# Attention phase: softmax-denominator additions moved to GpSimd pairs and rounds in all blocks but the last, a nine-slot probability ring, and a retimed prefetch schedule

A Trainium2 kernel in raw Bass, reviewed for correctness before it was run.

## The reference

~~~python
import numpy as np
import jax
import jax.numpy as jnp
def _softmax(x, axis=-1):
    return jax.nn.softmax(x, axis=axis)
def _gelu(x):
    return jax.nn.gelu(x, approximate=True)
def _silu(x):
    return jax.nn.silu(x)
def _sigmoid(x):
    return jax.nn.sigmoid(x)
def _layernorm(x, axis=-1, eps=1e-05):
    m = jnp.mean(x, axis=axis, keepdims=True)
    v = jnp.var(x, axis=axis, keepdims=True)
    return (x - m) / jnp.sqrt(v + eps)
def _scatter_add(tgt, idx, src, axis=0):
    return tgt.at[idx].add(src)
def _segment_sum(src, seg, n):
    return jax.ops.segment_sum(src, seg, n)
kernel_name = 'mk_cond_seq_d2_seqx_r2_2882f8'
def setup_inputs(seed: int=0):
    np.random.seed(seed)
    _w = jnp.asarray
    def _rec_inputs():
        import jax
        import jax.numpy as jnp
        _rk = jax.random.key(seed)
        x = 7.22e-05 + 1 * jax.random.normal(jax.random.fold_in(_rk, 1), (2, 2048, 512), jnp.float32)
        _lenS = 2048 - jax.random.randint(jax.random.fold_in(_rk, 7), (2,), 0, max(1, 2048 // 4) + 1, jnp.int32)
        _lenS2 = 2048 - jax.random.randint(jax.random.fold_in(_rk, 8), (2,), 0, max(1, 2048 // 4) + 1, jnp.int32)
        cond_1024 = 0.0061147 + 1.02565 * jax.random.normal(jax.random.fold_in(_rk, 11), (2, 512), jnp.float32)
        return (x, cond_1024)
    x, cond_1024 = _rec_inputs()
    def _L0_cond_setup():
        import jax, jax.numpy as jnp
        import numpy as np
        B, L, D, NH, MLP = (4, 1024, 512, 16, 2048)
        KD = D // NH
        EPS = 1e-05
        def layer_norm(x, scale=None):
            mu = jnp.mean(x, axis=-1, keepdims=True)
            var = jnp.var(x, axis=-1, keepdims=True)
            y = (x - mu) * jax.lax.rsqrt(var + EPS)
            return y * scale if scale is not None else y
        def rotary_pos_emb(x):
            dim, seq = (x.shape[-1], x.shape[-2])
            inv_freqs = 10000.0 ** (-jnp.arange(0, dim, 2, dtype=jnp.float32) / dim)
            grid = jnp.arange(seq, dtype=jnp.float32)[:, None] * inv_freqs[None, :]
            sin = jnp.repeat(jnp.sin(grid), 2, axis=-1)
            cos = jnp.repeat(jnp.cos(grid), 2, axis=-1)
            x1, x2 = (x[..., ::2], x[..., 1::2])
            xs = jnp.stack([-x2, x1], axis=-1).reshape(x.shape)
            return x * cos + xs * sin
        key = jax.random.key(seed)
        ks = jax.random.split(key, 11)
        def lin(k, fan_in, fan_out):
            return jax.random.normal(k, (fan_in, fan_out), jnp.float32) / np.sqrt(fan_in)
        return {'x': jax.random.normal(ks[0], (B, L, D), jnp.float32), 't_emb': jax.random.normal(ks[1], (B, 1, D), jnp.float32), 'w_scale': lin(ks[2], D, D), 'w_offset': lin(ks[3], D, D), 'wq': lin(ks[4], D, D), 'wk': lin(ks[5], D, D), 'wv': lin(ks[6], D, D), 'wo': lin(ks[7], D, D), 'mlp_ln_scale': jnp.ones((D,), jnp.float32), 'w1': lin(ks[8], D, MLP), 'w2': lin(ks[9], MLP, D)}
    _L0_cond_all = _L0_cond_setup()
    _L0_cond_in = {k: v for k, v in _L0_cond_all.items() if k in ('w_scale', 'w_offset', 'wq', 'wk', 'wv', 'wo', 'mlp_ln_scale', 'w1', 'w2')}
    del _L0_cond_all
    def _L1_cond_setup():
        import jax, jax.numpy as jnp
        import numpy as np
        B, S, D = (4, 2048, 512)
        H, K = (16, 64)
        DV = 512
        FINAL = H * K
        EPS_ATT = 1e-30
        EPS_LN = 1e-06
        key = jax.random.key(seed)
        ks = jax.random.split(key, 12)
        s = 0.02
        return {'inputs': jax.random.normal(ks[0], (B, S, D), jnp.float32), 'vector': jax.random.normal(ks[1], (B, DV), jnp.float32), 'attention_weights': jax.random.normal(ks[2], (D, H), jnp.float32) * s, 'temperature': jnp.ones((1, 1, H), jnp.float32), 'values': jax.random.normal(ks[3], (D, H, K), jnp.float32) * s, 'operator': jax.random.normal(ks[4], (FINAL, DV), jnp.float32) * s, 'ff1': jax.random.normal(ks[5], (DV + D, D), jnp.float32) * s, 'ff1_bias': jnp.zeros((1, 1, D), jnp.float32), 'ff2': jax.random.normal(ks[6], (D, D), jnp.float32) * s, 'ff2_bias': jnp.zeros((1, 1, D), jnp.float32), 'ln_gamma': jnp.ones((D,), jnp.float32), 'ln_beta': jnp.zeros((D,), jnp.float32)}
    _L1_cond_all = _L1_cond_setup()
    _L1_cond_in = {k: v for k, v in _L1_cond_all.items() if k in ('attention_weights', 'temperature', 'values', 'operator', 'ff1', 'ff1_bias', 'ff2', 'ff2_bias', 'ln_gamma', 'ln_beta')}
    del _L1_cond_all
    return {'x': x, 'cond_1024': cond_1024, 'L0_cond_w_scale': _L0_cond_in['w_scale'], 'L0_cond_w_offset': _L0_cond_in['w_offset'], 'L0_cond_wq': _L0_cond_in['wq'], 'L0_cond_wk': _L0_cond_in['wk'], 'L0_cond_wv': _L0_cond_in['wv'], 'L0_cond_wo': _L0_cond_in['wo'], 'L0_cond_mlp_ln_scale': _L0_cond_in['mlp_ln_scale'], 'L0_cond_w1': _L0_cond_in['w1'], 'L0_cond_w2': _L0_cond_in['w2'], 'L1_cond_attention_weights': _L1_cond_in['attention_weights'], 'L1_cond_temperature': _L1_cond_in['temperature'], 'L1_cond_values': _L1_cond_in['values'], 'L1_cond_operator': _L1_cond_in['operator'], 'L1_cond_ff1': _L1_cond_in['ff1'], 'L1_cond_ff1_bias': _L1_cond_in['ff1_bias'], 'L1_cond_ff2': _L1_cond_in['ff2'], 'L1_cond_ff2_bias': _L1_cond_in['ff2_bias'], 'L1_cond_ln_gamma': _L1_cond_in['ln_gamma'], 'L1_cond_ln_beta': _L1_cond_in['ln_beta']}
def reference(x, cond_1024, L0_cond_w_scale, L0_cond_w_offset, L0_cond_wq, L0_cond_wk, L0_cond_wv, L0_cond_wo, L0_cond_mlp_ln_scale, L0_cond_w1, L0_cond_w2, L1_cond_attention_weights, L1_cond_temperature, L1_cond_values, L1_cond_operator, L1_cond_ff1, L1_cond_ff1_bias, L1_cond_ff2, L1_cond_ff2_bias, L1_cond_ln_gamma, L1_cond_ln_beta):
    import jax
    import jax.numpy as jnp
    def _L0_cond_ref(x, t_emb, w_scale, w_offset, wq, wk, wv, wo, mlp_ln_scale, w1, w2):
        import jax, jax.numpy as jnp
        import numpy as np
        B, L, D, NH, MLP = (4, 1024, 512, 16, 2048)
        KD = D // NH
        EPS = 1e-05
        def layer_norm(x, scale=None):
            mu = jnp.mean(x, axis=-1, keepdims=True)
            var = jnp.var(x, axis=-1, keepdims=True)
            y = (x - mu) * jax.lax.rsqrt(var + EPS)
            return y * scale if scale is not None else y
        def rotary_pos_emb(x):
            dim, seq = (x.shape[-1], x.shape[-2])
            inv_freqs = 10000.0 ** (-jnp.arange(0, dim, 2, dtype=jnp.float32) / dim)
            grid = jnp.arange(seq, dtype=jnp.float32)[:, None] * inv_freqs[None, :]
            sin = jnp.repeat(jnp.sin(grid), 2, axis=-1)
            cos = jnp.repeat(jnp.cos(grid), 2, axis=-1)
            x1, x2 = (x[..., ::2], x[..., 1::2])
            xs = jnp.stack([-x2, x1], axis=-1).reshape(x.shape)
            return x * cos + xs * sin
        b, l, d = x.shape
        scale = t_emb @ w_scale
        offset = t_emb @ w_offset
        h = layer_norm(x) * scale + offset
        q = h @ wq / jnp.sqrt(jnp.asarray(d, h.dtype))
        q = q.reshape(b, l, NH, KD).transpose(0, 2, 1, 3)
        k = (h @ wk).reshape(b, l, NH, KD).transpose(0, 2, 1, 3)
        v = (h @ wv).reshape(b, l, NH, KD).transpose(0, 2, 1, 3)
        q = rotary_pos_emb(q)
        k = rotary_pos_emb(k)
        logits = jnp.einsum('bhik,bhjk->bhij', q, k)
        a = jax.nn.softmax(logits, axis=-1)
        y = jnp.einsum('bhij,bhjv->bhiv', a, v)
        y = y.transpose(0, 2, 1, 3).reshape(b, l, d)
        x = x + y @ wo
        h2 = layer_norm(x, mlp_ln_scale)
        h2 = jax.nn.gelu(h2 @ w1) @ w2
        return x + h2
    def _L1_cond_ref(inputs, vector, attention_weights, temperature, values, operator, ff1, ff1_bias, ff2, ff2_bias, ln_gamma, ln_beta):
        import jax, jax.numpy as jnp
        import numpy as np
        B, S, D = (4, 2048, 512)
        H, K = (16, 64)
        DV = 512
        FINAL = H * K
        EPS_ATT = 1e-30
        EPS_LN = 1e-06
        att = inputs @ attention_weights
        att = att - jnp.max(att, axis=1, keepdims=True)
        att = jnp.exp(att * temperature)
        v = jnp.einsum('bsi,ihk->bshk', inputs, values)
        cumv = jnp.cumsum(v, axis=1)
        counts = jnp.arange(1, S + 1, dtype=inputs.dtype)[None, :, None]
        denom = att * counts + EPS_ATT
        attn_out = att[..., None] * cumv / denom[..., None]
        attn_out = attn_out.reshape(attn_out.shape[0], S, FINAL)
        op = attn_out @ operator + vector[:, None, :]
        concat = jnp.concatenate([inputs, op], axis=-1)
        res = jax.nn.relu(concat @ ff1 + ff1_bias)
        res = res @ ff2 + ff2_bias + inputs
        mu = jnp.mean(res, axis=-1, keepdims=True)
        var = jnp.mean(jnp.square(res - mu), axis=-1, keepdims=True)
        xhat = (res - mu) * jax.lax.rsqrt(var + EPS_LN)
        return xhat * ln_gamma + ln_beta
    x = _L0_cond_ref(x, cond_1024[:, None, :], L0_cond_w_scale, L0_cond_w_offset, L0_cond_wq, L0_cond_wk, L0_cond_wv, L0_cond_wo, L0_cond_mlp_ln_scale, L0_cond_w1, L0_cond_w2)
    x = _L1_cond_ref(x, cond_1024, L1_cond_attention_weights, L1_cond_temperature, L1_cond_values, L1_cond_operator, L1_cond_ff1, L1_cond_ff1_bias, L1_cond_ff2, L1_cond_ff2_bias, L1_cond_ln_gamma, L1_cond_ln_beta)
    return x
_drawn_inputs = setup_inputs
def setup_inputs(seed=0):
    import zlib
    import numpy as np
    out = dict(_drawn_inputs(seed))
    spreads = {'L0_cond_mlp_ln_scale': (1.0, 0.2),
     'L1_cond_temperature': (1.0, 0.6),
     'L1_cond_ff1_bias': (0.0, 0.406),
     'L1_cond_ff2_bias': (0.0, 0.1),
     'L1_cond_ln_gamma': (1.0, 0.2),
     'L1_cond_ln_beta': (0.0, 0.1)}
    factors = {'L0_cond_w_scale': 2.72,
     'L0_cond_wq': 4.127,
     'L0_cond_wk': 4.14,
     'L1_cond_attention_weights': 64.0,
     'L1_cond_values': 4.354,
     'L1_cond_operator': 4.489}
    for name, (base, spread) in spreads.items():
        noise = np.random.default_rng([zlib.crc32(name.encode()), seed]).standard_normal(out[name].shape)
        drawn = base * np.exp(spread * noise) if base else spread * noise
        out[name] = jnp.asarray(drawn.astype(out[name].dtype))
    for name, factor in factors.items():
        out[name] = (out[name] * factor).astype(out[name].dtype)
    return out
~~~

## The kernel before

This version passed the check below.

Parts that the change does not touch are left out, as marked.

~~~python
from contextlib import ExitStack
import concourse.bass as bass
import numpy as np
from concourse import mybir
F32 = mybir.dt.float32
F32R = mybir.dt.float32r
ACT = mybir.ActivationFunctionType
ALU = mybir.AluOpType
AX = mybir.AxisListType
P = 128
B, L, D = 2, 2048, 512
DC = D // P
NH, KD = 16, 32
G = P // KD
NG = NH // G
MLP = 2048
MC = MLP // P
TB = 512
NB = L // TB
TT = TB // P
LT = L // P
H2, K2 = 16, 64
HK = H2 * K2
HC = HK // P
S3 = 3 * KD
HD = KD // 2
QK = 2 * NG
EPS1 = 1e-5
EPS2 = 1e-6
EPS_ATT = 1e-30
PR = 8
PE_SUMS = (8, 14)
PAIRS = (0, 3, 6, 9, 12)
POOL_FIRST = 2
POOL_ROUNDS = ((5, 0), (7, 5), (9, 3), (11, 6), (12, 11), (14, 9), (16, 15), (18, 12))
POOL_ADDS = G * len(POOL_ROUNDS)
LAST_SUMS = (8, 11, 12, 13, 14, 15)
LAST_ROUNDS = tuple(x for x in POOL_ROUNDS if x[1] not in LAST_SUMS)
K_AT = (2, 6, 10, 14, 18, 22)
V_AT = (26, 30)
LAST_AT = 5
STEPS = NB * LT
UNITS = NG * B
JOBS = G * TT
AHEAD = JOBS + 3
MAX_FROM = 5
NA = B * NB
STACK = 16 * 2 * 3
def clear(nc, sems):
    sems = list(sems)
    with nc.Block() as block:
        @block.sync
        def _(sp):
            for s in sems[0::4]:
                sp.sem_clear(s)
        @block.scalar
        def _(act):
            for s in sems[1::4]:
                act.sem_clear(s)
        @block.vector
        def _(dve):
            for s in sems[2::4]:
                dve.sem_clear(s)
        @block.gpsimd
        def _(pool):
            for s in sems[3::4]:
                pool.sem_clear(s)
def phase(nc, ctx, names):
    return {n: ctx.enter_context(nc.semaphore(n)) for n in names.split()}
def prepare(nc, c, a, t):
    with ExitStack() as ctx:
        def sb(name, shape, dt=F32):
            return ctx.enter_context(nc.sbuf_tensor(name, shape, dt))
        wh, wl = sb("qkv_hi", [P, DC, 3 * D], F32R), sb("qkv_lo", [P, DC, 3 * D], F32R)
        tab = sb("rotary", [P, 2, L])
        cond, b1 = sb("cond", [P, DC, B]), sb("b1_in", [P, DC])
        x = sb("x_in_sb", [P, 2, TT, D])
        st, mv = sb("x_stats", [P, 2, TT, 6]), sb("x_mv", [P, 2, TT, 2])
        va, sd, rs = sb("x_var", [P, 2, TT]), sb("x_sd", [P, 2, TT]), sb("x_rstd", [P, 2, TT])
        hf = sb("h_full", [P, DC, TB])
        hh, hl = sb("h_hi", [P, 2, DC, TB], F32R), sb("h_lo", [P, 2, DC, TB], F32R)
        ra, rb, rot = sb("rot_a", [P, 2, TB]), sb("rot_b", [P, 2, TB]), sb("rotated", [P, 2, TB])
        rh, rl = sb("rot_hi", [P, 4, TB]), sb("rot_lo", [P, 4, TB])
        wa, wb = rh, rl
        vst = sb("v_stage", [P, 2, NG, TT, P])
        ps = ctx.enter_context(nc.psum_tensor("ps_pre", [P, 8, 512], F32))
        raw = vst[:].rearrange("p a g j n -> p a (g j n)").rearrange("p a (f n) -> p a f n", f=DC)
        op = x[:].rearrange("p a j f -> p (a j f)").rearrange("p (k n) -> p k n", k=DC)
        ff, q1 = hf, hl[:, 0, 0, :]
        vrow = rot
        kept = vst[:, 0].rearrange("p g j n -> p (g j n)").rearrange("p (i n) -> p i n", i=4)
        pieces = [(i, slice(i * D, (i + 1) * D), slice(f, f + 2), float(D) ** -0.5 if i == 0 else 1.0)
                  for i in range(3) for f in (0, 2)]
        s = phase(nc, ctx, "pre_cond_in pre_w_in pre_ident_set pre_mem_set pre_vec_rows pre_vec_kept pre_vec_done pre_vec_out pre_tab_in0 pre_tab_in1 "
                           "pre_wq_in0 pre_wq_in1 pre_w_hi pre_w_lo pre_x_in0 pre_x_in1 pre_stats pre_aggr pre_var pre_root "
# ... lines 96 to 104 left out
        for n in range(NA):
            for kind, first, count in (("qk", n * QK, QK), ("v", n * TT, TT)):
                for i in range(count):
                    uses += [(kind, first + i)]
                    if n >= MAX_FROM:
                        uses += [("mx", early)]
                        early += 1
        uses += [("b1", 0)]
        for m in range(early, TT * AHEAD):
            uses += [("mx", m)]
            if m == TT * JOBS + TT - 1:
                uses += [("mt", 0)]
        at_use = {u: i for i, u in enumerate(uses)}
# ... lines 118 to 122 left out
        with nc.Block() as block:
# ... lines 124 to 200 left out
            def _(pe):
# ... lines 202 to 212 left out
                def turn(n, f):
# ... lines 214 to 220 left out
                    mm.then_inc(s["turned"], 1)
                def wait_product(n, i, chunk, first):
                    if n == 0 and i == 0 and chunk is not None:
                        pe.wait_ge(s["w_hi"], 2 * chunk + 2)
                    if n == 0 and i == 1 and chunk is not None:
                        pe.wait_ge(s["w_lo"], 2 * chunk + 2)
                    if first and i == 0:
                        pe.wait_ge(s["hi"], DC * (n + 1))
                    if first and i == 2:
                        pe.wait_ge(s["lo"], DC * (n + 1))
                def project(n, i):
# ... lines 232 to 240 left out
                def values(n, j):
                    number = n * TT + j
                    wait_bank("v", number)
                    for m, (w, h) in enumerate(((wh, hh), (wl, hh), (wh, hl))):
                        wait_product(n, m, 2 if j == 0 else None, False)
                        for f in range(DC):
                            mm = nc.tensor.matmul(bank("v", number), h[:, n % 2, f, j * P:(j + 1) * P],
# ... lines 248 to 267 left out
                def maxima(m):
                    j, key = m // TT, m % TT
                    h, rows = j // TT % G, slice(j % TT * P, (j % TT + 1) * P)
                    if j % TT == 0 and key == 0 and j < JOBS:
                        pe.wait_ge(s[f"head_in{h}"], 16 * 6)
                    if j == JOBS and key == 0:
                        pe.wait_ge(s["q1_in"], 16 * 3)
                    wait_bank("mx", m)
                    q = t["q0"][0:S3, h, rows] if j < JOBS else q1[0:S3, rows]
                    nc.tensor.matmul(bank("mx", m), q, t["k0"][0:S3, h, key * TB:(key + 1) * TB], start=True, stop=True)\
                        .then_inc(s["mm"], 1)
                def turn_maxima():
                    pe.wait_ge(s["neg_max"], 1)
                    wait_bank("mt", 0)
                    nc.tensor.transpose(bank("mt", 0)[0:JOBS, 0:P], t["nm"][:, 0, :], c["ident"][:]).then_inc(s["mm"], 1)
                def product(i, f):
                    if i == 0 and f == 0:
# ... lines 285 to 317 left out
                mm.then_inc(s["mm"], 1)
                for r, m in enumerate(range(m, TT * AHEAD)):
                    maxima(m)
                    if m == TT * JOBS + TT - 1:
                        turn_maxima()
                    if r < HC * DC:
                        product(r // DC, r % DC)
            @block.vector
            def _(dve):
# ... lines 327 to 365 left out
                def keep_max(m):
                    j, key = m // TT, m % TT
                    wait_done(dve, "mx", m)
                    if j == JOBS and key == 0:
                        dve.wait_ge(s["neg_max"], 1)
                    nc.vector.tensor_reduce(t["pm"][:, j % JOBS, key:key + 1], bank("mx", m), AX.X, ALU.max)\
                        .then_inc(s["mx_free"], 1)
                    if m == TT * JOBS - 1:
                        dve.wait_ge(s["mx_free"], TT * JOBS)
                        nc.vector.tensor_reduce(t["nm"][:, 0, :], t["pm"][:], AX.X, ALU.max, negate=True)\
                            .then_inc(s["neg_max"], 1)
                stats(0)
# ... lines 378 to 420 left out
                nc.vector.tensor_tensor(c["bias1"][:].rearrange("p (f b) -> p f b", b=B),
                                        bank("b1", 0)[:, 0:DC * B].rearrange("p (f b) -> p f b", b=B), b1b,
                                        ALU.add).then_inc(s["b1_out"], 1)
                for m in range(m, TT * AHEAD):
                    keep_max(m)
                    if m == TT * JOBS + TT - 1:
                        wait_done(dve, "mt", 0)
                        nc.vector.tensor_copy(t["mT"][:, 0, :], bank("mt", 0)[0:JOBS, 0:P]).then_inc(s["mt_out"], 1)
            @block.scalar
            def _(act):
# ... lines 431 to 519 left out
def plan():
    steps = []
    for unit in range(UNITS):
        b = unit % B
        for w in range(STEPS):
            j = w + AHEAD
            job = (b, j) if j < STEPS else (1 - b, j - STEPS) if unit + 1 < UNITS else None
            steps.append({"unit": unit, "b": b, "w": w, "n": w // LT, "k": w % LT, "job": job})
    return steps
def attend(nc, c, a, s, t, ps):
# ... lines 530 to 536 left out
    blocks = UNITS * NB
    ends = [at for at, st in enumerate(steps) if st["job"] and st["job"][1] % JOBS == JOBS - 1]
    end = len(steps)
    sums0 = t["v"][0:NH * NB, 0, 0:2 * TT, :].rearrange("p (a j) t -> p a (j t)", a=2)
    def shares(n):
        return (LAST_SUMS, LAST_ROUNDS) if n == blocks - 1 else (PE_SUMS, POOL_ROUNDS)
    def by_pe(w):
        return w % LT in shares(w // LT)[0]
    def added(w, h):
        k = w % LT - (w % LT - 1 in PAIRS)
        r = 0 if k == POOL_FIRST else [x for _, x in POOL_ROUNDS].index(k)
        return w // LT * POOL_ADDS + G * r + h + 1
    def pair_sem(n, k):
        m = n * len(PAIRS) + PAIRS.index(k)
        return s[f"paired{m % 2}"], 16 * (m // 2 + 1)
    def summed(w):
        return w // LT * len(PE_SUMS) + shares(w // LT)[0].index(w % LT) + 1
    def max_sem(e):
        return s[f"max_set{e % 2}"], 16 * G * (e // 2 + 1)
    clear(nc, s.values())
    with nc.Block() as block:
        @block.sync
        def _(sp):
# ... lines 560 to 589 left out
            def store_sums(i):
                g, cols = place(i)
                sp.wait_ge(s["l_kept"], i + 1)
                sp.dma_start(a["lS"][g * G:(g + 1) * G, cols], t["l"][0::KD, :]).then_inc(s["l_stored"], 16)
            load_q(0, 0, 1, "q_first1")
            sp.dma_start(t["v"][:, 0].rearrange("p k n -> p (k n)"), a["v"][0, 0:P, :]).then_inc(s["v_first"], 16)
            load_q(0, 0, 2, "q_first2")
            for at, st in enumerate(steps):
# ... lines 598 to 603 left out
                if unit + 1 < UNITS:
                    if w in K_AT or w in V_AT:
                        sp.wait_ge(s["score"], G * (base + w))
                    if w in K_AT:
                        load_k(gn, 1 - b, K_AT.index(w))
                    if w in V_AT:
                        if base:
                            sp.wait_ge(s["pv"], base)
                        load_v(gn, 1 - b, V_AT.index(w))
                    if w % LT == 1 and w > LT:
                        n = w // LT - 1
                        sp.wait_ge(s["score"], G * (base + LT * (n + 1)))
                        load_q(gn, 1 - b, n)
                if ending is not None:
                    e, n = ending
                    sp.wait_ge(s["mx_free"], mx_uses + (TT + 1 if st["job"] else 1))
# ... lines 620 to 626 left out
                if st["job"]:
                    mx_uses += TT
                    if at in ends:
                        ending = ended, st["job"][1] // JOBS
                        ended += 1
                if at == end - 18:
                    sp.wait_ge(s["l_stored"], 16 * (blocks - 3))
                    sp.wait_ge(s["pv"], (UNITS - 1) * STEPS)
                    sp.dma_start(sums0[:, 0, :], a["lS"][:, 0:L].rearrange("h (c t) -> h c t", t=TB)).then_inc(s["l_in"], 16)
                if at == end - 9:
                    sp.wait_ge(s["recip"], 1)
                    sp.dma_start(a["rl"][:, 0:L].rearrange("h (c t) -> h c t", t=TB), sums0[:, 1, :]).then_inc(s["rl_stored"], 16)
                if at >= LT and at % LT == 3:
                    store_values(at // LT - 1)
                if at >= LT and at % LT == LAST_AT + 3:
                    store_sums(at // LT - 1)
            store_values(blocks - 1)
# ... lines 644 to 654 left out
        def _(pe):
            mx_uses = 0
            def score(st, at, h):
                u = at * G + h
                if u >= 3:
                    pe.wait_ge(s["exp"], u - 2)
                b, n, k = st["b"], st["n"], st["k"]
                if at == STEPS and h == 0:
                    pe.wait_ge(s["ones_set"], 1)
                nc.tensor.matmul(sT[u % 3], kS[b][0:S3 + 1, h, k * P:(k + 1) * P],
                                 q_rows(n)[0:S3 + 1, h, :], start=True, stop=True)\
                    .then_inc(s["score"], 1)
            def wait_stacks(st):
                unit = st["unit"]
                b, j = st["job"]
                n = j // JOBS
                if b != st["b"]:
                    if n == 0:
                        pe.wait_ge(s["k_in"], STACK * (unit + 1))
                    pe.wait_ge(s[f"q_in{n}"], STACK * (unit + 1))
                elif n == NB - 1:
                    pe.wait_ge(s[f"q_in{n}"], STACK * (unit + 1))
                elif unit:
                    pe.wait_ge(s[f"q_in{n}"], STACK * unit)
                else:
                    pe.wait_ge(s[f"q_first{n}"], STACK)
            def maxima(st, k):
                nonlocal mx_uses
                b, j = st["job"]
                if k == 0 and (j % JOBS == 0 or (st["unit"], j) == (0, AHEAD)):
                    wait_stacks(st)
                if mx_uses >= 3:
                    pe.wait_ge(s["mx_free"], mx_uses - 2)
                n, h, q = j // JOBS, j // TT % G, j % TT
                nc.tensor.matmul(mx[mx_uses % 3], q_rows(n)[0:S3, h, q * P:(q + 1) * P],
                                 kS[b][0:S3, h, k * TB:(k + 1) * TB], start=True, stop=True).then_inc(s["mx_full"], 1)
                mx_uses += 1
            def turn_maxima(e):
                nonlocal mx_uses
                pe.wait_ge(s["neg_max"], e + 1)
                pe.wait_ge(s["mx_free"], mx_uses - 2)
                nc.tensor.transpose(mx[mx_uses % 3][0:JOBS, 0:P], t["nm"][:, e % 2, :], c["ident"][:])\
                    .then_inc(s["mx_full"], 1)
                mx_uses += 1
            def values(w):
                n, k = w // LT, w % LT
                unit = steps[w]["unit"]
                pe.wait_ge(s["exp"], G * (w + 1))
                if k == 0 and n:
                    pe.wait_ge(s["o_kept"], n)
                if w == 0:
                    pe.wait_ge(s["v_first"], 16)
                if unit and w % STEPS == 0:
                    pe.wait_ge(s["v_in"], 32 * unit)
                for h in range(G):
                    rows = slice(h * KD, (h + 1) * KD)
                    mm = nc.tensor.matmul(o_ps[rows, :], t["v"][:, steps[w]["b"], k, rows],
                                          t["p"][:, w % PR, h, :], start=(k == 0), stop=(k == LT - 1))
                mm.then_inc(s["pv"], 1)
            def sums(w):
                n, k = w // LT, w % LT
                if k == PE_SUMS[0] and n:
                    pe.wait_ge(s["l_kept"], n)
                pe.wait_ge(s["exp"], G * (w + 1))
                for h in range(G):
                    mm = nc.tensor.matmul(l_ps[h * KD:(h + 1) * KD, :], c["ones"][:, 0:KD], t["p"][:, w % PR, h, :],
                                          start=(k == PE_SUMS[0]), stop=False)
                mm.then_inc(s["psum"], 1)
            def last_sums(n):
                pe.wait_ge(s["acc_done"], POOL_ADDS * n + G * len(shares(n)[1]))
                for h in range(G):
                    mm = nc.tensor.matmul(l_ps[h * KD:(h + 1) * KD, :], c["ones"][:, 0:KD], t["acc"][:, n % 2, h, :],
                                          start=False, stop=True)
                mm.then_inc(s["sum_done"], 1)
            ended, ending = 0, None
            for at, st in enumerate(steps):
                if st["k"] == 0 and at:
                    sem, value = max_sem(at // LT - 1)
                    pe.wait_ge(sem, value)
                for i in range(G):
                    score(st, at, i)
                    if st["job"]:
                        maxima(st, i)
                if at:
                    values(at - 1)
                    if by_pe(at - 1):
                        sums(at - 1)
                    if at >= LT and at % LT == LAST_AT:
                        last_sums(at // LT - 1)
                if ending is not None:
                    turn_maxima(ending)
                    ending = None
                if at in ends:
                    ending = ended
                    ended += 1
            values(end - 1)
            sums(end - 1)
            last_sums(blocks - 1)
        @block.vector
        def _(dve):
            mx_uses, ended, ending = 0, 0, None
            def maxima(st, k):
                nonlocal mx_uses
                r = st["job"][1] % JOBS
                if r == 0 and k == 0 and ended:
                    dve.wait_ge(s["neg_max"], ended)
                dve.wait_ge(s["mx_full"], mx_uses + 1)
                nc.vector.tensor_reduce(t["pm"][:, r, k:k + 1], mx[mx_uses % 3], AX.X, ALU.max)\
                    .then_inc(s["mx_free"], 1)
                mx_uses += 1
            def end_maxima(e):
                dve.wait_ge(s["mx_free"], mx_uses)
                nc.vector.tensor_reduce(t["nm"][:, e % 2, :], t["pm"][:], AX.X, ALU.max, negate=True)\
                    .then_inc(s["neg_max"], 1)
            def keep_maxima(e):
                nonlocal mx_uses
                dve.wait_ge(s["mx_full"], mx_uses + 1)
                if e >= 2:
                    sem, value = max_sem(e - 2)
                    dve.wait_ge(sem, value)
                nc.vector.tensor_copy(t["mT"][:, e % 2, :], mx[mx_uses % 3][0:JOBS, 0:P]).then_inc(s["mx_free"], 1)
                mx_uses += 1
            for at, st in enumerate(steps):
                for i in range(TT if st["job"] else 0):
                    maxima(st, i)
                if ending is not None:
                    keep_maxima(ending)
                    ending = None
                if at in ends:
                    end_maxima(ended)
                    ending = ended
                    ended += 1
                if at == end - 12:
                    dve.wait_ge(s["l_in"], 16)
                    nc.vector.reciprocal(sums0[:, 1, :], sums0[:, 0, :]).then_inc(s["recip"], 1)
        @block.scalar
        def _(act):
            def exps(at, heads):
                for h in heads:
                    if at >= PR:
                        v = at - PR
                        if not by_pe(v):
                            act.wait_ge(s["acc_done"], added(v, h))
                        elif h == 0:
                            act.wait_ge(s["psum"], summed(v))
                        if h == 0:
                            act.wait_ge(s["pv"], v + 1)
                    act.wait_ge(s["score"], at * G + h + 1)
                    nc.scalar.activation(t["p"][:, at % PR, h, :], sT[(at * G + h) % 3], ACT.Exp)\
                        .then_inc(s["exp"], 1)
            def keep_values(n):
                act.wait_ge(s["pv"], LT * (n + 1))
                if n:
                    act.wait_ge(s["y_stored"], 16 * n)
                nc.scalar.activation(t["o"][:], o_ps, ACT.Copy).then_inc(s["o_kept"], 1)
            def keep_sums(n):
                act.wait_ge(s["sum_done"], n + 1)
                if n:
                    act.wait_ge(s["l_stored"], 16 * n)
                nc.scalar.activation(t["l"][:], l_ps, ACT.Copy).then_inc(s["l_kept"], 1)
            for at, st in enumerate(steps):
                if at >= LT and at % LT == 1:
                    keep_values(at // LT - 1)
                if at >= LT and at % LT == LAST_AT + 1:
                    keep_sums(at // LT - 1)
                exps(at, range(G))
            keep_values(blocks - 1)
            keep_sums(blocks - 1)
        @block.gpsimd
        def _(pool):
            def add_pair(n, k):
                w = n * LT + k
                pool.wait_ge(s["exp"], G * (w + 2))
                pool.wait_ge(s["pv"], w + 1)
                sem, value = pair_sem(n, k)
                nc.gpsimd.dma_start(t["p"][:, w % PR], t["p"][:, (w + 1) % PR], accum_op=ALU.add).then_inc(sem, 16)
            def add_round(n, r):
                k = shares(n)[1][r][1]
                w = n * LT + k
                if k in PAIRS:
                    sem, value = pair_sem(n, k)
                    pool.wait_ge(sem, value)
                for h in range(G):
                    pool.wait_ge(s["exp"], w * G + h + 1)
                    x = t["acc"][:, n % 2, h, :]
                    if r == 0:
                        if n >= 2:
                            pool.wait_ge(s["sum_done"], n - 1)
                        first = t["p"][:, POOL_FIRST % PR, h, :]
                    else:
                        pool.wait_ge(s["acc_done"], n * POOL_ADDS + G * (r - 1) + h + 1)
                        first = x
                    nc.gpsimd.tensor_tensor(x, first, t["p"][:, w % PR, h, :], ALU.add).then_inc(s["acc_done"], 1)
            nc.gpsimd.memset(t["k1"][S3:S3 + 1].bitcast(F32), 1.0).then_inc(s["ones_set"], 1)
            pool.wait_ge(s["ones_set"], 1)
            for at in range(end + LT):
                n, k = at // LT, at % LT
                if at < end and k - 2 in PAIRS and not by_pe(at - 2):
                    add_pair(n, k - 2)
                for r, (offset, _) in enumerate(shares(n)[1] if at < end else ()):
                    if offset == k:
                        add_round(n, r)
                for r, (offset, _) in enumerate(shares(n - 1)[1] if n else ()):
                    if offset == LT + k:
                        add_round(n - 1, r)
            nc.gpsimd.dma_reset()
def attention(nc, c, a, t):
    with ExitStack() as ctx:
        def sb(name, shape, dt=F32):
            return ctx.enter_context(nc.sbuf_tensor(name, shape, dt))
        t = dict(
            t, k1=sb("k_stack", [S3 + 1, G, L], F32R), q=sb("q_stack", [S3 + 1, G, L - TB], F32R),
            v=sb("v_tok", [P, B, LT, P]), p=sb("probs", [P, PR, G, TB]), acc=sb("prob_sums", [P, 2, G, TB]),
            o=sb("o_sb", [P, TB]), l=sb("l_sb", [P, TB]))
        ps = ctx.enter_context(nc.psum_tensor("ps_att", [P, 8, 512], F32))
        names = ("q_in0 q_in1 q_in2 q_in3 q_first1 q_first2 v_first k_in v_in mx_full mx_free neg_max max_set0 max_set1 "
                 "score exp pv psum acc_done paired0 paired1 l_in recip rl_stored sum_done o_kept l_kept y_stored l_stored "
                 "ones_set")
        s = phase(nc, ctx, " ".join("at_" + n for n in names.split()))
        s = {n[3:]: v for n, v in s.items()}
        attend(nc, c, a, s, t, ps)
AT_TURN, AT_LOGITS = (1, 2, 4, 6), (3, 8)
AT_OUT = (5, 7, 9, 11)
AT_RECIP, AT_ROOT = 12, 13
WOUT, WQ = DC, 4
CHUNKS = DC + 2 * MC
def feed_forward(nc, c, a):
    with ExitStack() as ctx:
        def sb(name, shape, dt=F32):
            return ctx.enter_context(nc.sbuf_tensor(name, shape, dt))
        woh, wol = sb("wo_hi", [P, DC, D], F32R), sb("wo_lo", [P, DC, D], F32R)
        w1h, w1l = sb("w1_hi", [P, DC, MLP], F32R), sb("w1_lo", [P, DC, MLP], F32R)
        w2h, w2l = sb("w2_hi", [P, MC, D], F32R), sb("w2_lo", [P, MC, D], F32R)
        awh, awl = sb("aw_hi", [P, DC, H2], F32R), sb("aw_lo", [P, DC, H2], F32R)
        awr, lns = sb("aw_raw", [P, DC, H2]), sb("ln_scale_sb", [P, DC])
        x, z = sb("ff_x", [P, TT, D]), sb("ff_z", [P, TT, D])
        yr, rt = sb("ff_y", [P, DC, P]), sb("ff_rl", [P, DC, P])
        yh, yl = sb("ff_y_hi", [P, DC, P], F32R), sb("ff_y_lo", [P, DC, P], F32R)
        hh, hl = sb("ff_h_hi", [P, DC, TB], F32R), sb("ff_h_lo", [P, DC, TB], F32R)
        gf = sb("ff_g", [P, TB])
        gh, gl = sb("ff_g_hi", [P, 2, TB], F32R), sb("ff_g_lo", [P, 2, TB], F32R)
        zf = sb("ff_zT", [P, DC, P])
        zh, zl = sb("ff_zT_hi", [P, DC, 2 * P], F32R), sb("ff_zT_lo", [P, DC, 2 * P], F32R)
        at_sb, am = sb("ff_att", [H2, TB]), sb("ff_amax", [H2, NA])
        st, mv = sb("ff_stats", [P, TT, 6]), sb("ff_mv", [P, TT, 2])
        va, sd, rs = sb("ff_var", [P, TT]), sb("ff_sd", [P, TT]), sb("ff_rstd", [P, TT])
        ps = ctx.enter_context(nc.psum_tensor("ps_ff", [P, 8, 512], F32))
        s = phase(nc, ctx, "ff_l_in ff_recip ff_rl_stored ff_small_in ff_wq_in0 ff_wq_in1 ff_wq_in2 ff_wq_in3 ff_w_hi ff_w_lo "
                           "ff_aw_hi ff_aw_lo ff_x_in ff_y_first0 ff_y_first1 ff_y_in ff_y_n ff_y_hi ff_y_lo ff_o ff_x1 ff_stats ff_aggr ff_var "
# ... lines 904 to 921 left out
        def chunks_at(n, m):
            if n == -1:
                return [m] if 4 <= m < WOUT + 2 * WQ else []
            first = WOUT + 2 * WQ + 2 * m
            return [i for i in (first, first + 1) if i < CHUNKS] if n == 0 else []
        def up_chunks(m):
            return WOUT + 2 * WQ * (m // WQ) + WQ
        uses = []
        for n in turns:
            for m in range(MC):
                if n >= 1:
                    uses += [("tz", (n - 1) * TT + AT_TURN.index(m))] if m in AT_TURN else []
                    uses += [("lg", (n - 1) * 2 + AT_LOGITS.index(m))] if m in AT_LOGITS else []
                if n + 1 < NA:
                    uses += [("o", (n + 1) * TT + AT_OUT.index(m))] if m in AT_OUT else []
            if n + 1 < NA:
                uses += [("tb", (n + 1) * TT + j) for j in range(TT)]
# ... lines 939 to 944 left out
        with nc.Block() as block:
            @block.sync
            def _(sp):
# ... lines 948 to 1000 left out
                for n in turns:
                    for m in range(MC):
# ... lines 1003 to 1007 left out
                        if n >= 1 and m in AT_TURN:
                            store_zT((n - 1) * TT + AT_TURN.index(m))
                        if n >= 1 and m == AT_LOGITS[1]:
                            sp.wait_ge(s["att_out"], 2 * n)
                            sp.dma_start(a["att"][:, (n - 1) * TB:n * TB], at_sb[:]).then_inc(s["att_stored"], 16)
                        if n + 1 < NA:
                            if n >= 0 and m + 1 in AT_OUT[:-1]:
                                load_y(n + 1, AT_OUT.index(m + 1) + 1)
                            if m in AT_OUT:
                                store_x1(n + 1, AT_OUT.index(m))
                        for i in chunks_at(n, m):
                            if i + 4 < CHUNKS:
# ... lines 1020 to 1034 left out
            def _(pe):
# ... lines 1036 to 1100 left out
                for n in turns:
                    inside, ahead = 0 <= n < NA, n + 1 < NA
                    for m in range(MC):
# ... lines 1104 to 1110 left out
                        if n >= 1 and m in AT_TURN:
                            turn("tz", (n - 1) * TT + AT_TURN.index(m), z, "z")
                        if n >= 1 and m in AT_LOGITS:
                            logits((n - 1) * 2 + AT_LOGITS.index(m))
                        if ahead and m in AT_OUT:
                            project((n + 1) * TT + AT_OUT.index(m))
                    if ahead:
                        for j in range(2, TT):
# ... lines 1119 to 1122 left out
            def _(act):
# ... lines 1124 to 1152 left out
                for n in turns:
                    inside, ahead = 0 <= n < NA, n + 1 < NA
                    for m in range(MC):
# ... lines 1156 to 1161 left out
                        if n >= 1 and m in AT_TURN:
                            keep_zT((n - 1) * TT + AT_TURN.index(m))
                        if ahead and m + 1 in AT_OUT:
                            y_hi((n + 1) * TT + AT_OUT.index(m + 1))
                        if ahead and m == AT_ROOT:
                            root(n + 1)
# ... lines 1168 to 1175 left out
            def _(dve):
# ... lines 1177 to 1236 left out
                for n in turns:
                    inside, ahead = 0 <= n < NA, n + 1 < NA
                    for m in range(MC):
# ... lines 1240 to 1245 left out
                        if n >= 1 and m in AT_TURN:
                            split_zT((n - 1) * TT + AT_TURN.index(m))
                        if n >= 1 and m in AT_LOGITS:
                            keep_logits((n - 1) * 2 + AT_LOGITS.index(m))
                        if ahead and m + 1 in AT_OUT:
                            y_lo((n + 1) * TT + AT_OUT.index(m + 1))
                        if ahead and m in AT_OUT:
                            add_x((n + 1) * TT + AT_OUT.index(m))
                        if ahead and m == AT_OUT[-1]:
                            variance(n + 1)
# ... lines 1256 to 1274 left out
            def _(pool):
                for n in turns:
                    for m in range(MC):
# ... lines 1278 to 1284 left out
                        if n + 1 < NA and m + 2 in AT_OUT:
                            j = AT_OUT.index(m + 2)
                            v = (n + 1) * TT + j
                            if n >= 0:
# ... lines 1289 to 1297 left out
def average(nc, c, a):
    with ExitStack() as ctx:
        def sb(name, shape, dt=F32):
            return ctx.enter_context(nc.sbuf_tensor(name, shape, dt))
# ... lines 1302 to 1317 left out
        ps = ctx.enter_context(nc.psum_tensor("ps_avg", [P, 8, 512], F32))
# ... lines 1319 to 1341 left out
        LOW_POOL, PARTS_AT, SUMS_DVE = 3, HC - DC - 1, (0, 1)
# ... lines 1343 to 1355 left out
        with nc.Block() as block:
# ... lines 1357 to 1422 left out
            def _(pe):
                def open_relu(n):
# ... lines 1425 to 1427 left out
                    for m in range(DC):
                        if n:
                            pe.wait_ge(s["rf"], DC * (n - 1) + m + 1)
                        for i, (x, y) in enumerate(((fh, xh), (fl, xh), (fh, xl))):
# ... lines 1432 to 1435 left out
                            for f in range(DC):
                                mm = nc.tensor.matmul(acc[m], x[:, f, m * P:(m + 1) * P], y[:, f, :],
                                                      start=(i == 0 and f == 0), stop=False)
                    mm.then_inc(s["aw"], 1)
                def values(n, h):
# ... lines 1441 to 1454 left out
                def gated(n, h):
# ... lines 1456 to 1459 left out
                    for m in range(DC):
                        for i, (x, y) in enumerate(((wh, ah), (wl, ah), (wh, al))):
                            if i == 1 and m == 0 and n == 0 and h % 4 == 0:
                                wait_low(pe, WP + h // 4)
                            if i == 2 and m == 0:
                                pe.wait_ge(s["a_lo"], v + 1)
                            mm = nc.tensor.matmul(acc[m], x[:, h, m * P:(m + 1) * P], y[:, v % 2, :], start=False,
                                                  stop=(h == HC - 1 and i == 2))
                    mm.then_inc(s["aw"], 1)
# ... lines 1469 to 1509 left out
            def _(act):
# ... lines 1511 to 1540 left out
                act.wait_ge(s["scale"], 1)
                nc.scalar.activation(lg, lg, ACT.Exp, bias=nb[:], scale=tmp[:]).then_inc(s["exp"], 1)
                weight_hi(1)
                weight_hi(2)
# ... lines 1545 to 1579 left out
            def _(dve):
# ... lines 1581 to 1651 left out
                weight_lo(FF1)
                dve.wait_ge(s["exp"], 1)
                nc.vector.tensor_tensor(cnt, lg, cnt, ALU.mult).then_inc(s["cnt"], 1)
                dve.wait_ge(s["cnt"], 1)
# ... lines 1656 to 1699 left out
            def _(pool):
# ... lines 1701 to 1705 left out
                for n in range(NA):
                    for f in range(DC):
                        if n == 0 or f not in SUMS_DVE:
                            sum_lo(n, f)
                    for i in range(LOW_POOL if n == 0 else len(weights), len(weights)):
# ... lines 1711 to 1731 left out
def program(nc, a, stop=9):
    def scratch(name, shape):
        return nc.dram_tensor(name, shape, F32).ap()
# ... lines 1735 to 1739 left out
    with ExitStack() as ctx:
        def sb(name, shape, dt=F32):
            return ctx.enter_context(nc.sbuf_tensor(name, shape, dt))
        c = {"ident": sb("ident", [P, P]), "ones": sb("ones", [P, KD]), "scale": sb("scale_all", [P, DC * B]),
             "offset": sb("offset_all", [P, DC * B]), "bias1": sb("bias1_all", [P, DC * B])}
        with ExitStack() as inner:
            def first(name, shape, dt=F32):
                return inner.enter_context(nc.sbuf_tensor(name, shape, dt))
            t = dict(k0=first("k_first", [S3 + 1, G, L], F32R), q0=first("q_first", [S3 + 1, G, TB], F32R),
                     pm=first("part_max", [P, JOBS, L // TB]), nm=first("neg_max_sb", [P, 2, JOBS]),
                     mT=first("max_turned", [JOBS, 2, P], F32R))
            prepare(nc, c, a, t)
            attention(nc, c, a, t)
# ... lines 1753 to 1760 left out
def rotary_table():
    freq = (np.float32(10000.0) ** (-np.arange(0, KD, 2, dtype=np.float32) / np.float32(KD))).astype(np.float32)
    grid = (np.arange(L, dtype=np.float32)[:, None] * freq[None, :]).astype(np.float64).T
    cos, sin = np.tile(np.cos(grid), (2 * G, 1)), np.tile(np.sin(grid), (2 * G, 1))
# ... lines 1765 to 1768 left out
def laid_out(i):
    w = {n: np.asarray(i[n]) for n in i}
    qkv = np.concatenate([by_halves(w["L0_cond_wq"]), by_halves(w["L0_cond_wk"]), w["L0_cond_wv"]], 1)
    return {
# ... lines 1773 to 1779 left out
        "temp": np.ascontiguousarray(np.tile(np.repeat(w["L1_cond_temperature"].reshape(H2), NB), B).reshape(P, 1)),
# ... lines 1781 to 1787 left out
        "counts": np.ascontiguousarray(np.tile(np.arange(1, L + 1, dtype=np.float32).reshape(NB, TB), (B * H2, 1))),
    }
def kernel(**inputs):
    import concourse.bacc as bacc
    from concourse.bass_utils import run_bass_kernel_spmd
    nc = bacc.Bacc("TRN2", target_bir_lowering=False, num_devices=1)
    arrays, a = {}, {}
    for name, v in laid_out(inputs).items():
        arrays[f"in_{name}"] = v
        a[name] = nc.dram_tensor(f"in_{name}", v.shape, mybir.dt.from_np(v.dtype), kind="ExternalInput").ap()
    a["out"] = nc.dram_tensor("out", (B * L, D), F32, kind="ExternalOutput").ap()
# ... lines 1799 to 1802 left out
~~~

## The change

The denominators of all blocks but the last are now summed without TensorE `sums` matmuls. Seven accumulating DMAs fold neighbouring probability tiles together, eight GpSimd rounds fold those into `acc`, and one ones-matmul in `last_sums` opens and closes the PSUM group. The probability ring grows from 8 to 9 slots so that the later rounds have time, with slot numbers taken from the global step. The row-max look-ahead becomes `JOBS + 4`, and the K, V and sum-store points move to suit the new timing.

~~~diff
--- before.py
+++ after.py
@@ -27,23 +27,23 @@
 QK = 2 * NG
 EPS1 = 1e-5
 EPS2 = 1e-6
 EPS_ATT = 1e-30
-PR = 8
-PE_SUMS = (8, 14)
-PAIRS = (0, 3, 6, 9, 12)
-POOL_FIRST = 2
-POOL_ROUNDS = ((5, 0), (7, 5), (9, 3), (11, 6), (12, 11), (14, 9), (16, 15), (18, 12))
+PR = 9
+PE_SUMS = ()
+PAIRS = (0, 2, 5, 7, 9, 11, 14)
+POOL_FIRST = 4
+POOL_ROUNDS = ((5, 0), (7, 2), (10, 5), (12, 7), (14, 9), (16, 11), (18, 13), (20, 14))
 POOL_ADDS = G * len(POOL_ROUNDS)
-LAST_SUMS = (8, 11, 12, 13, 14, 15)
+LAST_SUMS = (11, 12, 13, 14, 15)
 LAST_ROUNDS = tuple(x for x in POOL_ROUNDS if x[1] not in LAST_SUMS)
-K_AT = (2, 6, 10, 14, 18, 22)
-V_AT = (26, 30)
-LAST_AT = 5
+K_AT = (2, 6, 9, 18, 22, 25)
+V_AT = (34, 38)
+LAST_AT = 10
 STEPS = NB * LT
 UNITS = NG * B
 JOBS = G * TT
-AHEAD = JOBS + 3
+AHEAD = JOBS + 4
 MAX_FROM = 5
 NA = B * NB
 STACK = 16 * 2 * 3
 def clear(nc, sems):
@@ -712,20 +712,24 @@
                                           t["p"][:, w % PR, h, :], start=(k == 0), stop=(k == LT - 1))
                 mm.then_inc(s["pv"], 1)
             def sums(w):
                 n, k = w // LT, w % LT
-                if k == PE_SUMS[0] and n:
+                opening = shares(n)[0].index(k) == 0
+                if opening and n:
                     pe.wait_ge(s["l_kept"], n)
                 pe.wait_ge(s["exp"], G * (w + 1))
                 for h in range(G):
                     mm = nc.tensor.matmul(l_ps[h * KD:(h + 1) * KD, :], c["ones"][:, 0:KD], t["p"][:, w % PR, h, :],
-                                          start=(k == PE_SUMS[0]), stop=False)
+                                          start=opening, stop=False)
                 mm.then_inc(s["psum"], 1)
             def last_sums(n):
+                opening = not shares(n)[0]
+                if opening and n:
+                    pe.wait_ge(s["l_kept"], n)
                 pe.wait_ge(s["acc_done"], POOL_ADDS * n + G * len(shares(n)[1]))
                 for h in range(G):
                     mm = nc.tensor.matmul(l_ps[h * KD:(h + 1) * KD, :], c["ones"][:, 0:KD], t["acc"][:, n % 2, h, :],
-                                          start=False, stop=True)
+                                          start=opening, stop=True)
                 mm.then_inc(s["sum_done"], 1)
             ended, ending = 0, None
             for at, st in enumerate(steps):
                 if st["k"] == 0 and at:
@@ -839,19 +843,20 @@
                     x = t["acc"][:, n % 2, h, :]
                     if r == 0:
                         if n >= 2:
                             pool.wait_ge(s["sum_done"], n - 1)
-                        first = t["p"][:, POOL_FIRST % PR, h, :]
+                        pool.wait_ge(s["exp"], (n * LT + POOL_FIRST) * G + h + 1)
+                        first = t["p"][:, (n * LT + POOL_FIRST) % PR, h, :]
                     else:
                         pool.wait_ge(s["acc_done"], n * POOL_ADDS + G * (r - 1) + h + 1)
                         first = x
                     nc.gpsimd.tensor_tensor(x, first, t["p"][:, w % PR, h, :], ALU.add).then_inc(s["acc_done"], 1)
             nc.gpsimd.memset(t["k1"][S3:S3 + 1].bitcast(F32), 1.0).then_inc(s["ones_set"], 1)
             pool.wait_ge(s["ones_set"], 1)
             for at in range(end + LT):
                 n, k = at // LT, at % LT
-                if at < end and k - 2 in PAIRS and not by_pe(at - 2):
-                    add_pair(n, k - 2)
+                if 2 <= at < end and (at - 2) % LT in PAIRS and not by_pe(at - 2):
+                    add_pair((at - 2) // LT, (at - 2) % LT)
                 for r, (offset, _) in enumerate(shares(n)[1] if at < end else ()):
                     if offset == k:
                         add_round(n, r)
                 for r, (offset, _) in enumerate(shares(n - 1)[1] if n else ()):
~~~

## The check

The check is the build for the chip, then a run in the instruction-level simulator with its race detector on. The run must end, and the outputs must be finite and agree with the reference within bounds. The ways it can end:

A. it passes
B. a data race: two accesses to the same memory (SBUF, PSUM or DRAM) that nothing orders, a PSUM bank conflict among them
C. a semaphore race: a wait that different increments can meet, or an increment or clear that is not ordered with a wait and can change what the wait sees
D. deadlock or hang: instructions wait on each other for ever, whether the build finds the cycle, the simulator stops, or the run times out
E. NaN or inf turns up in an output or on the way
F. wrong values: finite, but they differ from the reference by more than the check allows
G. a read of memory that was never written or still holds another tile's data, or an access out of bounds
H. the build refuses the kernel: no space, an operand or instruction that the hardware rules do not allow, or a check of the builder such as low-precision accumulation
I. the chip stops the program with an error

## The review, before the run

**Coverage of the sum.** The pairs are (0,1), (2,3), (5,6), (7,8), (9,10), (11,12) and (14,15). Tile 4 is `POOL_FIRST` and tile 13 is added alone, so all 16 tiles are counted once. In the last block, `LAST_ROUNDS` is the first five rounds and TensorE takes 11 to 15, which is again complete. `added` indexes the full tuple, and the prefix keeps that index right.

**SBUF.** The attention tensors take 164 KiB with `p` at 72 KiB. `k0` and `q0` add 40 KiB and the small tiles about 2 KiB, giving about 206.1 KiB. The untouched `feed_forward` allocates about 207.7 KiB and built, so this fits.

**Ring reuse.** Every use of `p` now takes the global step modulo `PR`, including `(n * LT + POOL_FIRST) % PR`. ACT waits for `added(v, h)` and `pv` before it rewrites slot `v + 9`. The tightest case is the round at 20, which needs exps through relative step 19, while tile 14's slot is rewritten at 23. No cycle follows. The new `exp` wait for tile 4 is needed and present.

**PSUM group `l_ps`.** `last_sums` opens with `start=True` after `l_kept >= n`. In the last block, `sums` at k=11 opens after `l_kept >= 31`, which ACT reaches at step 507, and PE asks for it at step 508. Each head has its own 32-partition quadrant. This is safe.

**`acc` buffers.** Round 0 of block n waits for `sum_done >= n - 1`, and rounds stay in order because offset 20 is k=4 of the next block, before offset 5. `acc_done` totals 32 per block and 20 in the last, as `last_sums` expects.

**Look-ahead 20.** Preparation computes jobs 16 to 19, which are four row groups of `q1`, within its 512 columns. Attention starts at job 20, and groups end at k=11. The max DMA follows at sync step 12, before `store_sums` at 13 and before PE's wait at step 16. K loads finish by w=25 against use at 44, and V loads by 38 against 64. The wait at `end - 18` needs 29 stores, and sync has issued 30 by then.

**Pair semaphores.** This is the place that deserves the least trust. `pair_sem` gives pair number `m = n * len(PAIRS) + PAIRS.index(k)` the semaphore `paired{m % 2}` and the value `16 * (m // 2 + 1)`. That is sound only if Pool waits for pair m before it issues pair m+2.

Issue steps are k+2: 2, 4, 7, 9, 11, 13, 16, then 18 and 20 for the next block's pairs 0 and 2. Waiting rounds are at 5, 7, 10, 12, 14, 16 and 20. The first six pairs keep the rule: 5 before 7, 7 before 9, 10 before 11, 12 before 13, 14 before 16, 16 before 18.

Pair 14 does not. At relative step 20 the Pool loop first runs `add_pair((at - 2) // LT, (at - 2) % LT)`, which issues pair 2 of the next block. Only afterwards does it reach round `(20, 14)`, which waits for pair 14.

For n=0, pair (0,14) is m=6 and pair (1,2) is m=8. Both use `paired0`, and the wait is for 64. Three pair DMAs can be in flight over two semaphores.

Nothing else closes this. Before issuing m=8, Pool waits for `exp` through step 19 and for `pv`. ACT's step 19 waits for no Pool round later than the one for tile 10, at offset 14. Round `(18, 13)` follows the round for pair 11. Neither depends on pair 14's DMA.

The Trainium skill's page "DMA: Bandwidth & Descriptors" says that DMAs on the same queue are not ordered in completion. It also says that two in flight on one semaphore can satisfy an intermediate wait early. Increments of m=8 can therefore meet the wait meant for m=6, and the add could read slot 14 before the fold lands. The pattern repeats at each of the 31 block boundaries. The old offsets never broke the rule: pair 12 was awaited at 18 and pair 3 of the next block was issued at 21.

**Numerics.** Only the order of fp32 additions changes.

Chances: A 0.16, B 0.08, C 0.66, D 0.03, E 0.01, F 0.02, G 0.01, H 0.02, I 0.01.

Forecast: C.

## The result

The version failed with a semaphore race.

~~~text
SemaphoreRace: Pool (I-26680) waits for semaphore $180 at_paired0 >= 64, which can be met by Pool (I-26646) (incremented it to 64) and also by Pool (I-26677) (incremented it to 80): on hardware the wait may pass after either.
~~~

## The repair

A later version passed the same check. Against the failing version:

~~~diff
--- before.py
+++ after.py
@@ -542,19 +542,19 @@
         return (LAST_SUMS, LAST_ROUNDS) if n == blocks - 1 else (PE_SUMS, POOL_ROUNDS)
     def by_pe(w):
         return w % LT in shares(w // LT)[0]
     def added(w, h):
         k = w % LT - (w % LT - 1 in PAIRS)
         r = 0 if k == POOL_FIRST else [x for _, x in POOL_ROUNDS].index(k)
         return w // LT * POOL_ADDS + G * r + h + 1
     def pair_sem(n, k):
         m = n * len(PAIRS) + PAIRS.index(k)
-        return s[f"paired{m % 2}"], 16 * (m // 2 + 1)
+        return s[f"paired{m % 3}"], 16 * (m // 3 + 1)
     def summed(w):
         return w // LT * len(PE_SUMS) + shares(w // LT)[0].index(w % LT) + 1
     def max_sem(e):
         return s[f"max_set{e % 2}"], 16 * G * (e // 2 + 1)
     clear(nc, s.values())
     with nc.Block() as block:
         @block.sync
         def _(sp):
             mx_uses, ended, ending = 0, 0, None
@@ -867,19 +867,19 @@
     with ExitStack() as ctx:
         def sb(name, shape, dt=F32):
             return ctx.enter_context(nc.sbuf_tensor(name, shape, dt))
         t = dict(
             t, k1=sb("k_stack", [S3 + 1, G, L], F32R), q=sb("q_stack", [S3 + 1, G, L - TB], F32R),
             v=sb("v_tok", [P, B, LT, P]), p=sb("probs", [P, PR, G, TB]), acc=sb("prob_sums", [P, 2, G, TB]),
             o=sb("o_sb", [P, TB]), l=sb("l_sb", [P, TB]))
         ps = ctx.enter_context(nc.psum_tensor("ps_att", [P, 8, 512], F32))
         names = ("q_in0 q_in1 q_in2 q_in3 q_first1 q_first2 v_first k_in v_in mx_full mx_free neg_max max_set0 max_set1 "
-                 "score exp pv psum acc_done paired0 paired1 l_in recip rl_stored sum_done o_kept l_kept y_stored l_stored "
+                 "score exp pv psum acc_done paired0 paired1 paired2 l_in recip rl_stored sum_done o_kept l_kept y_stored l_stored "
                  "ones_set")
         s = phase(nc, ctx, " ".join("at_" + n for n in names.split()))
         s = {n[3:]: v for n, v in s.items()}
         attend(nc, c, a, s, t, ps)
 AT_TURN, AT_LOGITS = (1, 2, 4, 6), (3, 8)
 AT_OUT = (5, 7, 9, 11)
 AT_RECIP, AT_ROOT = 12, 13
 WOUT, WQ = DC, 4
 CHUNKS = DC + 2 * MC
~~~

## Which parts matter

Each of these was run through the same check:

- only the part of the repair at lines 876 to 876 (from `"score exp pv psum acc_done paired0 paired1 l_in recip rl_stored sum_d`) of the failing version: failed with a semaphore race, as before

## Why

**The fault.** `pair_sem` numbers the pair DMAs `m = n * len(PAIRS) + PAIRS.index(k)` and gives number m the semaphore `paired{m % 2}` with the wait value `16 * (m // 2 + 1)`. Two semaphores are enough only if Pool has waited for pair m before it issues pair m+2. The change raised `PAIRS` from five entries to seven and retimed `POOL_ROUNDS`, and the rule broke at one place.

**The schedule, in steps from the start of a block.** The pairs are issued at k+2, so at 2, 4, 7, 9, 11, 13 and 16. The next block's first two pairs are issued at 18 and 20. The rounds that wait for the seven pairs stand at 5, 7, 10, 12, 14, 16 and 20.

For the first six pairs the wait comes before the second next issue: 5 before 7, 7 before 9, 10 before 11, 12 before 13, 14 before 16, 16 before 18. For the last one, pair 14, both fall in step 20. In that step the loop body first runs `add_pair((at - 2) // LT, (at - 2) % LT)`. Only afterwards does it reach the loop over `shares(n - 1)[1]`, where `if offset == LT + k:` selects the round `(20, 14)`.

**The message.** A wait for 64 on `paired0` means an even m with `m // 2 + 1` equal to 4, so m = 6, which is pair 14 of block 0. The increment to 80 belongs to m = 8, pair 2 of block 1. Pool issues m = 8 and then waits for m = 6.

Nothing in between closes the gap. The `exp` and `pv` waits of `add_pair` concern the probability tiles and their use by TensorE. The last round before step 20, `(18, 13)`, waits for no pair. Both DMAs can therefore be in flight when Pool waits for 64, and the tool reports that the increment of either can meet that wait. By the same count m = 7n+6 and m = 7n+8 collide at each of the 31 block boundaries. The message names one of them.

The old schedule kept the rule. Its last pair, 12, was awaited at 18, and pair 3 of the next block was issued at 21.

**The repair.** `s[f"paired{m % 3}"], 16 * (m // 3 + 1)` asks only that pair m be awaited before pair m+3 is issued. The closest places are m = 2, awaited at 10 with m = 5 issued at 13, and m = 6, awaited at 20 with m = 9 issued at 23. At step 20 the three pairs in flight, 6, 7 and 8, now have a semaphore each. This cures the race, because no increment of a later pair can reach the semaphore before the earlier wait has passed.

The added name `paired2` only creates the semaphore that `pair_sem` looks up. Alone it was run and failed as before, so the remapping does the work. The remapping alone was not run. By the code, it would look up a key that `s` does not have.

The rest of the change stands in the passing version: the nine-slot ring, the opening of the group in `last_sums`, the new look-ahead and the K and V points. They have no part in this failure, apart from the pair and round tables.

Running the rounds of a step before `add_pair` would also put the wait for m = 6 before the issue of m = 8. That was not run.

**Not settled.** No run shows whether the simulated output of the failing version was numerically wrong.

## On a chip

It could do harm on a chip: the Trainium skill's page "DMA: Bandwidth & Descriptors" states that two DMAs in flight on one semaphore can satisfy a wait early, because the later one's engines each add to the count as they finish. Pool could then add tile 14 before tile 15 was folded into it, which would leave some softmax denominators too small; that consequence is read from the code and was not run.

## The review in hindsight

The forecast and the cause were both right. The deciding step was to turn the semaphore numbering into a condition, "sound only if Pool waits for pair m before it issues pair m+2", and then to lay the issue steps beside the waiting rounds across the block boundary.

Step numbers alone gave a tie at 20. The review settled it by the order inside the Pool loop, with `add_pair` ahead of the rounds. It then named m=6, m=8, `paired0` and the value 64, and all of these agree with the tool's message.

It also checked that no other wait closed the gap: ACT's step 19 waits for no Pool round later than the one at offset 14, and `(18, 13)` waits for no pair. The comparison with the old offsets, 18 before 21, showed why the earlier version had passed. No real flaw shows in the steps that led to the forecast.

## What to carry to other kernels

When DMAs take turns on N semaphores and each has its own wait, the issue of number m+N must be ordered after the completion of number m, as by a wait for it; where the issuing engine alone waits for them, as here, look at that engine's own order. Recheck this whenever the number of transfers per block or the step at which they are consumed changes, and follow the numbering across the block boundary. Where issue and wait fall in the same step, the order of statements in the loop body decides. Count the largest number of transfers issued and not yet awaited: where each has its own wait, a rotation over fewer semaphores breaks the rule, and declaring one more does nothing until the mapping uses it.
